# A change to a kernel

A Trainium2 kernel in raw Bass. Each change is traced through the code before it is run; then its result is given, and at the end why.

## The kernel

This version passes the check below. Parts that the changes do not touch are left out, as marked.

~~~python
import numpy as np
import concourse.bass as bass
from concourse import mybir
from contextlib import ExitStack
fp32 = mybir.dt.float32
bf16 = mybir.dt.bfloat16
fp16 = mybir.dt.float16
i32 = mybir.dt.int32
u32 = mybir.dt.uint32
ALU = mybir.AluOpType
ACT = mybir.ActivationFunctionType
AX = mybir.AxisListType
N, D = 625, 256
NT, TP = 5, 125
KC = D // 128
# ... lines 16 to 19 left out
NG = ET // EG
# ... lines 21 to 23 left out
NE, HID = 8, 682
HH = HID // 2
HC = 3
# ... lines 27 to 40 stand in the diff
            return ctx.enter_context(nc.sbuf_tensor(name, shape, dt))
        def sem(name):
            return ctx.enter_context(nc.semaphore(name))
# ... lines 44 to 52 left out
        NLATE = 5
        late_flat = W13[:, NE - NLATE:NE, :, :].rearrange("p e k n -> p (e k n)")
# ... lines 55 to 57 left out
        X = late_flat[0:TP, 6624:7904].rearrange("p (i n) -> p i n", i=NT)
        cnt = late_flat[0:TP, 7904:11029].rearrange("p (i n) -> p i n", i=NT)
        edgesg = late_flat[0:NG, 7904:7904 + EG * TP].bitcast(i32)
# ... lines 61 to 68 stand in the diff
        rope = CM[0:TP, 1250:1890].rearrange("p (k i c) -> p k i c", k=2, i=NT)
        yat = CM[0:TP, 1890:2402].rearrange("p (u n) -> p u n", u=2)
# ... lines 71 to 82 stand in the diff
        QKV_MEM = sb("QKV_MEM", [128, 3140])
# ... lines 84 to 91 stand in the diff
        srcf = ER[0:TP, 160:320]
        dstrel = ER[0:TP, 320:1120].rearrange("p (b t) -> p b t", b=NT)
        dsti = ER[0:TP, 1120:1280].bitcast(i32)
        srci = ER[0:TP, 1280:1440].bitcast(i32)
        iota16 = ER[0:TP, 1440:1756].bitcast(fp16)[:, 0:N]
        xnT = sb("xnT", [128, KC, N])
# ... lines 98 to 103 stand in the diff
        bqk = sb("bqk", [128, 4])
        ln2r = sb("ln2r", [TP, D])
        ln2 = ln2r[:, :]
        cf = sb("cf", [128, 128 + 160])
# ... lines 108 to 113 stand in the diff
        identb = cbf[0:TP, 256:256 + TP]
        causal = cbf[0:TP, 384:384 + TP]
        powm = sb("powm", [TP, 80])
        st = sb("st", [TP, NT, 6])
        mv = sb("mv", [TP, NT, 2])
        v_eps = sb("v_eps", [TP, 2 * NT])
        rstd = sb("rstd", [TP, 2 * NT])
# ... lines 121 to 125 left out
        crow = sb("crow", [1, 512])
        rr = sb("rr", [1, 920])
        rangei = sb("rangei", [1, 2, NT], i32)
        mn = sb("mn", [TP, 20])
        den = sb("den", [TP, 20])
        rd = sb("rd", [TP, 4])
        mn2 = sb("mn2", [TP, 20])
# ... lines 133 to 145 stand in the diff
            sem(n) for n in ("var1", "rstd1", "xn_done", "xnT_ps", "xnT_done"))
        bq_scaled, qk_ps, qk_done, vs_ps, vs_copied, vs_done = (
            sem(n) for n in ("bq_scaled", "qk_ps", "qk_done", "vs_ps", "vs_copied", "vs_done"))
        gmm_done, gmm_ps, range_done = sem("gmm_done"), sem("gmm_ps"), sem("range_done")
# ... lines 150 to 160 left out
        h_done, hT_ps, hT_done, qkv_ps, qkr_done, vc_done, qkT_ps, qkT_done, qkr_used = (
            sem(n) for n in ("h_done", "hT_ps", "hT_done", "qkv_ps", "qkr_done", "vc_done", "qkT_ps",
                             "qkT_done", "qkr_used"))
        qkv_used = sem("qkv_used")
        S2_ps, max2_done, exp2_done, ET_ps, ET_done, AV2_done, y_done, O2_used = (
            sem(n) for n in ("S2_ps", "max2_done", "exp2_done", "ET_ps", "ET_done", "AV2_done",
                             "y_done", "O2_used"))
# ... lines 168 to 184 stand in the diff
            sp.dma_start(X, x.rearrange("(i p) c -> p i c", p=TP)).then_inc(ld_x, 16)
            sp.dma_start(cf[:, :], c_f32).then_inc(ld_const, 16)
            sp.dma_start(edgesg, edge_groups).then_inc(ld_edges, 16)
            sp.dma_start(crow[:, :], c_row).then_inc(ld_edges, 16)
# ... lines 189 to 200 left out
            sp.dma_start(rope, c_rope).then_inc(ld_const, 16)
            sp.dma_start(wqkv, w_ffn_qkv).then_inc(ld_ffn, 16)
            sp.dma_start(wo[:, :, :], w_ffn_o).then_inc(ld_ffn, 16)
            sp.dma_start(wr[:, :, :], w_router).then_inc(ld_ffn, 16)
# ... lines 205 to 215 stand in the diff
            sp.wait_ge(M2_done, 1)
            for e in range(NE):
                for j in range(2):
                    sp.dma_start(W2[:, e, HC * j:HC * j + 2, :],
                                 w2[e, HH * j:HH * j + 256, :].rearrange("(k p) d -> p k d", p=128)
# ... lines 221 to 242 stand in the diff
            def link(ins):
                steps[0] += 1
                ins.then_inc(link_pool, 1)
# ... lines 246 to 254 stand in the diff
            nc.gpsimd.tensor_scalar(bqk[:, 0:2], bqk[:, 0:2], -1.0 / 8.0, 0.0, ALU.mult, ALU.add).then_inc(bq_scaled, 1)
            pool.wait_ge(wmean_done, 1)
            wk3 = wkv.rearrange("p k (h c) -> p (k h) c", c=C)
            nc.gpsimd.tensor_tensor(wk3, wk3, wmean[:, :].unsqueeze(2).to_broadcast([128, 32, C]),
                                    ALU.subtract).then_inc(wkv_centred, 1)
# ... lines 260 to 278 left out
            for i in range(NT):
                kk = kvc[0:TP, i, 0:512].rearrange("p (h c) -> p h c", c=C)
                nc.gpsimd.tensor_tensor(kk, kk, rkv[:, i, :].unsqueeze(2).to_broadcast([TP, MH, C]),
                                        ALU.mult).then_inc(kv_normed, 1)
            mask(NT - 1)
            pool.wait_ge(varg, 1)
# ... lines 285 to 315 stand in the diff
                act.wait_ge(xnT_ps, i + 1)
                nc.scalar.copy(xnT[:, :, i * TP:(i + 1) * TP],
                               ps[:, i % 2, 0:256].rearrange("p (k n) -> p k n", k=KC)[:, :, 0:TP]).then_inc(xnT_done, 1)
            act.wait_ge(bq_scaled, 1)
            for j in range(8):
                m, (a, b) = j // 2, HALVES[j % 2]
                act.wait_ge(qk_ps, j + 1)
                nc.scalar.activation(gqkT[:, m, a:b], ps[:, 2 + j % 4, 0:b - a], ACT.Identity,
                                     bias=bqk[:, m:m + 1], scale=-0.125 if m < 2 else 1.0).then_inc(qk_done, 1)
# ... lines 325 to 393 left out
            def ffn_ET(n):
# ... lines 395 to 398 left out
                nc.scalar.copy(AT[:, n % 2, 0:i + 1, :],
                               flat(4)[0:TP, 0:640].rearrange("p (j n) -> p j n", j=NT)[:, 0:i + 1, 0:TP]).then_inc(ET_done, 1)
            def ffn_yT(i):
# ... lines 402 to 407 stand in the diff
                if n >= 3:
                    act.wait_ge(ET_ps, n - 2)
                w = TP * (i + 1)
                nc.scalar.activation(E[:, n % 3, 0:w], flat(2 * (n % 2))[0:TP, 0:w], ACT.Exp,
                                     bias=mn2[:, n:n + 1], scale=1.0,
# ... lines 413 to 430 stand in the diff
            def silu(s, j):
# ... lines 432 to 434 left out
                nc.scalar.activation(sl[:, j, :], ps[:, 2 * j, 0:HH], ACT.Silu).then_inc(silu_done, 1)
            def hT_copy(s, j):
# ... lines 437 to 443 stand in the diff
            silu(0, 1)
            with act.Fori(0, iters) as m:
# ... lines 446 to 454 left out
        def _(pe):
            def two_transposes(bank, rows, src_parts=TP):
                for k in range(KC):
                    ins = nc.tensor.transpose(ps[:, bank, 128 * k:128 * k + src_parts],
                                              rows[:, 128 * k:128 * (k + 1)], ident[0:src_parts, 0:src_parts])
                return ins
# ... lines 461 to 486 left out
            def zeros(start):
                nc.tensor.matmul(big, zero16[:, 0:128], zero16, start=start, stop=not start)
                return nc.tensor.matmul(small, zero16[:, 0:128], zero16[:, 0:N - 512], start=start, stop=not start)
# ... lines 490 to 507 left out
            def mix_kv(i):
                if i >= 2:
                    pe.wait_ge(sq_done, i - 1)
                for j in range(2):
                    for k in range(KC):
                        ins = nc.tensor.matmul(ps[0:TP, 2 + 2 * (i % 2) + j, :], xnT[:, k, i * TP:(i + 1) * TP],
# ... lines 514 to 520 stand in the diff
                    pe.wait_ge(vs_copied, i - 1)
                for k in range(KC):
# ... lines 523 to 647 left out
            def ffn_T(n):
# ... lines 649 to 654 stand in the diff
                ins.then_inc(ET_ps, 1)
# ... lines 656 to 664 left out
            def ffn_yT(i):
                pe.wait_ge(y_done, i + 1)
                if i:
                    pe.wait_ge(x2_done, i)
                two_transposes(7, yat[:, i % 2, :]).then_inc(yT_ps, 1)
            def ffn_wo(i):
                pe.wait_ge(yT_done, i + 1)
                if i:
                    pe.wait_ge(x2_done, i)
                for k in range(KC):
# ... lines 675 to 680 stand in the diff
                    pe.wait_ge(exp2_done, n - 1)
# ... lines 682 to 700 left out
                if n >= 2:
# ... lines 702 to 740 stand in the diff
                for g in range(2):
                    for k in range(KC):
# ... lines 743 to 767 left out
            pe.wait_ge(x2_done, NT)
            pe.wait_ge(ld_w, 16 * (NE - NLATE))
# ... lines 770 to 783 stand in the diff
                    e = expert(s)
# ... lines 785 to 791 stand in the diff
                    down(s - 1, e_last)
            gT(2 * iters, 0)
            down(2 * iters, expert(2 * iters))
        @block.vector
        def _(dve):
            steps = [0]
            def link(ins):
                steps[0] += 1
                ins.then_inc(link_dve, 1)
                dve.wait_ge(link_dve, steps[0])
# ... lines 802 to 855 left out
            for b in range(NT):
                first = dve.value_load(rangei[0:1, 0, b:b + 1], min_val=0, max_val=NG - 1)
                last = dve.value_load(rangei[0:1, 1, b:b + 1], min_val=1, max_val=NG)
                with dve.Fori(first, last) as gi:
                    done = dve.snap(seq, min_val=0, max_val=NT * ET)
                    r = ring[:, bass.ds(dve.snap(slot, min_val=0, max_val=SLOTS - 1), 1), :, :].rearrange("p a k n -> p (a k) n")
                    for k in range(EG):
# ... lines 863 to 865 left out
                        nc.vector.tensor_scalar(r[:, k, 640:768], iota16[:, 0:128],
                                                dstrel[:, b, bass.ds(EG * gi + k, 1)], None,
                                                ALU.is_equal).then_inc(oh_built, 1)
# ... lines 869 to 871 left out
# ... lines 872 to 878 stand in the diff
                                                  1.0 / N, None, ALU.mult)
# ... lines 880 to 884 left out
            def gnn_weigh(n):
                dve.wait_ge(exp_done, n + 1)
                nc.vector.tensor_tensor_reduce(out=E[:, n % 3, :], in0=E[:, n % 3, :], in1=cnt[:, n // 4, :], scale=1.0,
                                               scalar=0.0, op0=ALU.mult, op1=ALU.add,
                                               accum_out=den[:, n:n + 1]).then_inc(A_done, 1)
# ... lines 890 to 958 left out
            def ffn_y(i):
# ... lines 960 to 962 left out
                nc.vector.tensor_tensor(yat[:, i % 2, :].rearrange("p (h c) -> p h c", c=C),
                                        ps[0:TP, 6, 0:256].rearrange("p (h c) -> p h c", c=C),
                                        rd[:, :].unsqueeze(2).to_broadcast([TP, H, C]), ALU.mult).then_inc(y_done, 1)
                dve.wait_ge(y_done, i + 1)
                dve.sem_inc(O2_used, 1)
# ... lines 968 to 1080 stand in the diff
        return w.T.reshape(k // 128, 128, n).transpose(1, 0, 2)
# ... lines 1082 to 1090 left out
    ident = np.eye(128, dtype=np.float32)
    c_f32 = np.zeros((128, 288), np.float32)
# ... lines 1093 to 1099 stand in the diff
    c_bf[:, 0:128] = r[:, None] < r[None, :]
# ... lines 1101 to 1106 left out
    c_rope = np.stack([np.concatenate([cos, cos], 1), np.concatenate([-sin, sin], 1)])
    c_row = np.zeros((1, 512), np.float32)
# ... lines 1109 to 1115 left out
    return dict(
# ... lines 1117 to 1133 left out
        c_f32=c_f32,
        c_bf16=c_bf.astype(bf),
# ... lines 1136 to 1141 stand in the diff
    from concourse.bass_utils import run_bass_kernel_spmd as _run
# ... lines 1143 to 1149 left out
~~~

## The check

Each version is built for the chip and then run in the instruction-level simulator with its race detector on. The run must end, and the outputs must be finite and agree with the reference within bounds. A version can fail by a data race, a semaphore race, a deadlock, NaN or inf, wrong values, a read of memory that it has not written, or a refusal by the build. The simulator fills memory that was never written with NaN and refuses most reads of bytes that still belong to an earlier tile. The race detector takes semaphore waits and drains, with what follows from them, as order. Queue order serves between TensorE's matmuls and transposes, except in the row-tile case below; on another engine it does not order a compute instruction's write after an earlier compute instruction's read, whatever the distance. It also counts as data races, when nothing orders them, two engines on one PSUM bank and 32-partition quadrant, reads included; two matmuls from different row tiles of one tiling mode into one bank and quadrant; and two Pool instructions in which different Q7 cores both read or both write the same 16 partitions, the cores being counted from each operand's start partition. A wait on an engine's compute instruction covers its earlier compute instructions. Most reads of SBUF or PSUM bytes last written under another tensor's name are refused, padding included.

## Change 1, to the kernel above

~~~diff
--- before.py
+++ after.py
@@ -27,14 +27,17 @@
 HCW = (128, 128, HH - 256)
 MAXB = 17
 NB = MAXB + 1
+CAP = 640
+RW = D + 2
+XROWS = NE * CAP + 128
 EPS = 1e-5
 EPS_RMS = 1e-6
 BIG = 1e30
 def build(nc, x, edge_groups, edge_src, edge_dst, w_gnn, b_gnn_qk, b_gnn_vs, w_mix_kv, w_mix_q,
           w_mix_out, rows, w_ffn_qkv, w_ffn_o, ln1_col, w_router, w13, w2, c_f32, c_bf16, c_iota,
-          c_rope, c_row, out):
-    xg = nc.dram_tensor("xg_scratch", (NB * 128, D), fp32, kind="Internal").ap()
-    yg = nc.dram_tensor("yg_scratch", (MAXB * 128, D), fp32, kind="Internal").ap()
+          c_rope, c_row, c_pad, out):
+    xg = nc.dram_tensor("xg_scratch", (XROWS, RW), fp32, kind="Internal").ap()
+    acc = nc.dram_tensor("acc_scratch", (N + 128, D), fp32, kind="Internal").ap()
     ctx = ExitStack()
     with ctx:
         def sb(name, shape, dt=fp32):
@@ -61,8 +64,8 @@
         dbd = late_flat[:, 11029:11541].rearrange("p (e n) -> p e n", e=4)
         bvs = late_flat[0:TP, 11541:12053]
         M2 = late_flat[:, 12053:12565].rearrange("p (k n) -> p k n", k=KC)
-        zrow = late_flat[:, 12565:12821]
-        rowv = late_flat[0:TP, 12821:13589].rearrange("p (k n) -> p k n", k=3)
+        pad = late_flat[:, 12565:12565 + RW]
+        rowv = late_flat[0:TP, 12823:13591].rearrange("p (k n) -> p k n", k=3)
         gamma, beta, bout = (rowv[:, k, :] for k in range(3))
         CM = sb("CM", [128, 4352])
         AT = CM[0:TP, 0:1250].rearrange("p (u j n) -> p u j n", u=2, j=NT)
@@ -71,12 +74,11 @@
         yT = CM[:, 2402:2902].rearrange("p (u k n) -> p u k n", u=2, k=KC)
         wqkv = CM[:, 2902:3926].rearrange("p (k n) -> p k n", k=KC)
         zero16 = CM[:, 3926:4182].bitcast(fp16)
-        xblk = CM[:, 0:512].rearrange("p (u n) -> p u n", u=2)
-        xTb = CM[:, 512:1024].rearrange("p (u k n) -> p u k n", u=2, k=KC)
-        gb = CM[:, 1024:1024 + 4 * HH].rearrange("p (u j n) -> p u j n", u=2, j=2)
-        hTb = CM[:, 2390:2390 + 768].rearrange("p (j k n) -> p j k n", j=2, k=HC)
-        yb = CM[:, 3158:3158 + 512].rearrange("p (u n) -> p u n", u=2)
-        sl = CM[:, 3670:3670 + 2 * HH].rearrange("p (j n) -> p j n", j=2)
+        xblk = CM[:, 0:2 * RW].rearrange("p (u n) -> p u n", u=2)
+        xTb = CM[:, 516:1028].rearrange("p (u k n) -> p u k n", u=2, k=KC)
+        gb = CM[:, 1028:1028 + 4 * HH].rearrange("p (u j n) -> p u j n", u=2, j=2)
+        hTb = CM[:, 2392:2392 + 768].rearrange("p (j k n) -> p j k n", j=2, k=HC)
+        sl = CM[:, 3160:3160 + 2 * HH].rearrange("p (j n) -> p j n", j=2)
         NEARLY = 3
         ring = W13[:, 0:NEARLY, :, :].rearrange("p e k n -> p (e k n)")[0:TP, 0:SLOTS * EG * 384].bitcast(fp16)
         ring = ring.rearrange("p (s k n) -> p s k n", s=SLOTS, k=EG)
@@ -84,8 +86,7 @@
         QKT = QKV_MEM[:, 0:1875].rearrange("p (m n) -> p m n", m=3)
         Vc = QKV_MEM[0:TP, 1875:1875 + 640].rearrange("p (i n) -> p i n", i=NT)
         qkr = QKV_MEM[0:TP, 2515:2515 + 384]
-        Y1 = QKV_MEM[0:TP, 0:1280].rearrange("p (i n) -> p i n", i=NT)
-        Y2 = QKV_MEM[0:TP, 1280:2560].rearrange("p (i n) -> p i n", i=NT)
+        yb = QKV_MEM[:, 0:512].rearrange("p (u n) -> p u n", u=2)
         ER = sb("ER", [128, 1888])
         E = ER[0:TP, 0:1875].rearrange("p (s n) -> p s n", s=3)
         dstf = ER[0:TP, 0:160]
@@ -98,6 +99,7 @@
         xn = sb("xn", [TP, NT, D])
         x1 = sb("x1", [TP, NT, D])
         hrow = sb("hrow", [TP, NT, D])
+        rowbuf = hrow[:, :, :].rearrange("p i n -> p (i n)")[:, 0:4 * RW].rearrange("p (u k n) -> p u k n", u=2, k=2)
         wo = sb("wo", [128, KC, D])
         wr = sb("wr", [128, KC, NE])
         ln1c = sb("ln1c", [128, KC])
@@ -108,6 +110,8 @@
         ident = cf[:, 0:128]
         iota8 = cf[0:TP, 128:136]
         thr = cf[0:TP, 136:141]
+        ids = cf[0:TP, 141:146]
+        region = cf[0:TP, 146:154]
         cbf = sb("cbf", [128, 4 * 128], bf16)
         tri = cbf[0:TP, 0:TP]
         ones = cbf[0:TP, 128:128 + TP]
@@ -133,13 +137,16 @@
         den2 = sb("den2", [TP, 20])
         rt = sb("rt", [TP, 864])
         rti = sb("rti", [TP, 64], u32)
-        blki = sb("blki", [1, 32], i32)
+        blki = sb("blki", [1, 2 * NB + 4], i32)
+        slot_w = sb("slot_w", [128, 2])
+        slot_id = sb("slot_id", [128, 2], i32)
         ps = ctx.enter_context(nc.psum_tensor("ps", [128, 8, 512], fp32))
         def flat(b, n=1024):
             return ps[:, b:b + (n + 511) // 512, :].rearrange("p b n -> p (b n)")[:, 0:n]
         ld_x, ld_const, ld_edges, ld_gnn, ld_mix, ld_ffn, ld_rows = (
             sem(n) for n in ("ld_x", "ld_const", "ld_edges", "ld_gnn", "ld_mix", "ld_ffn", "ld_rows"))
-        ld_w, ld_late, xg_zeroed = sem("ld_w"), sem("ld_late"), sem("xg_zeroed")
+        ld_w, ld_late, xg_emptied = sem("ld_w"), sem("ld_late"), sem("xg_emptied")
+        ld_pad, acc_emptied, acc_stored = sem("ld_pad"), sem("acc_emptied"), sem("acc_stored")
         link_dve, link_pool = sem("link_dve"), sem("link_pool")
         consts_set = sem("consts_set")
         var1, rstd1, xn_done, xnT_ps, xnT_done = (
@@ -168,17 +175,25 @@
         yT_ps, yT_done, wo_ps, x2_done = (sem(n) for n in ("yT_ps", "yT_done", "wo_ps", "x2_done"))
         ms3, r3, flat_done, flatT_ps, flatT_done, logit_ps = (
             sem(n) for n in ("ms3", "r3", "flat_done", "flatT_ps", "flatT_done", "logit_ps"))
-        rmax_done, rexp_done, sel_done, rank_ps, blk_done, slot_done, scattered = (
-            sem(n) for n in ("rmax_done", "rexp_done", "sel_done", "rank_ps", "blk_done", "slot_done",
-                             "scattered"))
+        rmax_done, rexp_done, sel_done, rank_ps, rank_used, blk_done, slot_done = (
+            sem(n) for n in ("rmax_done", "rexp_done", "sel_done", "rank_ps", "rank_used", "blk_done",
+                             "slot_done"))
+        scattered = [sem("scattered0"), sem("scattered1")]
         xblk_ld = [sem("xblk_ld0"), sem("xblk_ld1")]
-        y_stored, last_y_stored, y_free = sem("y_stored"), sem("last_y_stored"), sem("y_free")
+        y_added, last_y_added, y_free = sem("y_added"), sem("last_y_added"), sem("y_free")
+        y_seen = sem("y_seen")
         mxT_ps, mxT_done, ab_ps, silu_done, g_done, gT_ps, gT_copied, y_ps, y_copied = (
             sem(n) for n in ("mxT_ps", "mxT_done", "ab_ps", "silu_done", "g_done", "gT_ps",
                              "gT_copied", "y_ps", "y_copied"))
-        y_gathered, out_done, out_stored = sem("y_gathered"), sem("out_done"), sem("out_stored")
+        res_done, meta_done, out_stored = sem("res_done"), sem("meta_done"), sem("out_stored")
         block = ctx.enter_context(nc.Block())
         MIX_OUT = (9, 11, 13, 15, 17)
+        FT_BANK = (5, 5, 7, 0, 2)
+        LG_BANK = (5, 5, 1, 1, 3)
+        def R(i, a, n):
+            return rt[:, 64 * (i + 1) + a:64 * (i + 1) + a + n]
+        def sel_of(i):
+            return rt[:, 840 + 4 * i:844 + 4 * i].bitcast(bf16)
         HALVES = ((0, 313), (313, 625))
         @block.sync
         def _(sp):
@@ -205,11 +220,11 @@
             sp.dma_start(ln1c[:, :], ln1_col).then_inc(ld_ffn, 16)
             for e in range(NEARLY, NE - NLATE):
                 sp.dma_start(W13[:, e, :, :], w13[:, e, :, :]).then_inc(ld_w, 16)
-            sp.wait_ge(consts_set, 3)
-            sp.dma_start(xg.rearrange("(p j) c -> p j c", p=128),
-                         zrow.unsqueeze(1).to_broadcast([128, NB, D])).then_inc(xg_zeroed, 16)
-            sp.dma_start(yg.rearrange("(p j) c -> p j c", p=128),
-                         zrow.unsqueeze(1).to_broadcast([128, MAXB, D])).then_inc(xg_zeroed, 16)
+            sp.dma_start(pad, c_pad).then_inc(ld_pad, 16)
+            sp.wait_ge(ld_pad, 16)
+            sp.dma_start(xg.rearrange("(j p) c -> p j c", p=128),
+                         pad.unsqueeze(1).to_broadcast([128, XROWS // 128, RW])).then_inc(xg_emptied, 16)
+            sp.dma_start(acc[N:N + 128, :], pad[:, 0:D]).then_inc(acc_emptied, 16)
             sp.wait_ge(cnt_ps, NT)
             for e in range(NEARLY):
                 sp.dma_start(W13[:, e, :, :], w13[:, e, :, :]).then_inc(ld_w, 16)
@@ -221,22 +236,32 @@
                                  ).then_inc(ld_late, 16)
                     sp.dma_start(W2[0:HCW[2], e, HC * j + 2, :],
                                  w2[e, HH * j + 256:HH * (j + 1), :]).then_inc(ld_late, 16)
+            sp.wait_ge(xg_emptied, 16)
+            sp.wait_ge(acc_emptied, 16)
             sp.wait_ge(var2, 1)
             for e in range(NE - NLATE, NE):
                 sp.dma_start(W13[:, e, :, :], w13[:, e, :, :]).then_inc(ld_late, 16)
-            sp.wait_ge(scattered, 16 * 2 * NT)
+            for i in range(NT):
+                sp.wait_ge(res_done, i + 1)
+                sp.dma_start(acc[i * TP:(i + 1) * TP, :], x1[:, i, :]).then_inc(acc_stored, 16)
+            def rows_of(s):
+                return sp.value_load(blki[0:1, bass.ds(s + NB, 1)], min_val=0, max_val=NE * CAP)
             sp.wait_ge(blk_done, 1)
-            iters = sp.value_load(blki[0:1, NB:NB + 1], min_val=1, max_val=(MAXB - 1) // 2)
-            sp.dma_start(xblk[:, 0, :], xg[0:128, :]).then_inc(xblk_ld[0], 16)
-            sp.dma_start(xblk[:, 1, :], xg[128:256, :]).then_inc(xblk_ld[1], 16)
+            iters = sp.value_load(blki[0:1, 2 * NB:2 * NB + 1], min_val=1, max_val=(MAXB - 1) // 2)
+            first, second = rows_of(0), rows_of(1)
+            sp.wait_ge(scattered[0], 32 * 3)
+            sp.wait_ge(scattered[1], 32 * 2)
+            sp.dma_start(xblk[:, 0, :], xg[bass.ds(first, 128), :]).then_inc(xblk_ld[0], 16)
+            sp.dma_start(xblk[:, 1, :], xg[bass.ds(second, 128), :]).then_inc(xblk_ld[1], 16)
             with sp.Fori(0, iters) as m:
                 for u, s in ((0, 2 * m + 1), (1, 2 * m + 2)):
+                    row = rows_of(s + 1)
                     sp.wait_ge(mxT_ps, s)
-                    sp.dma_start(xblk[:, u, :], xg[bass.ds(s * 128 + 128, 128), :]).then_inc(xblk_ld[u], 16)
-            for i in range(NT):
-                sp.wait_ge(out_done, i + 1)
-                sp.dma_start(out.rearrange("(i p) c -> p i c", p=TP)[:, i, :], x1[:, i, :]).then_inc(out_stored, 16)
-            sp.wait_ge(out_stored, 16 * NT)
+                    sp.wait_ge(meta_done, s)
+                    sp.dma_start(xblk[:, u, :], xg[bass.ds(row, 128), :]).then_inc(xblk_ld[u], 16)
+            sp.wait_ge(last_y_added, 16)
+            sp.dma_start(out, acc[0:N, :]).then_inc(out_stored, 16)
+            sp.wait_ge(out_stored, 16)
         @block.gpsimd
         def _(pool):
             steps = [0]
@@ -246,9 +271,8 @@
                 pool.wait_ge(link_pool, steps[0])
             nc.gpsimd.memset(powm[:, :], -0.5).then_inc(consts_set, 1)
             nc.gpsimd.memset(zero16, 0.0).then_inc(consts_set, 1)
-            nc.gpsimd.memset(zrow, 0.0).then_inc(consts_set, 1)
             nc.gpsimd.memset(dbd, 0.0).then_inc(consts_set, 1)
-            pool.wait_ge(consts_set, 4)
+            pool.wait_ge(consts_set, 3)
             pool.wait_ge(var1, 1)
             nc.gpsimd.tensor_tensor(rstd[:, 0:NT], v_eps[:, 0:NT], powm[:, 0:NT], ALU.pow).then_inc(rstd1, 1)
             pool.wait_ge(ld_gnn, 48)
@@ -285,31 +309,39 @@
             nc.gpsimd.tensor_tensor(rstd[:, 0:NT], v_eps[:, 0:NT], powm[:, 0:NT], ALU.pow).then_inc(rstdg, 1)
             pool.wait_ge(var2, 1)
             nc.gpsimd.tensor_tensor(rstd[:, :], v_eps[:, :], powm[:, 0:2 * NT], ALU.pow).then_inc(r2, 1)
-            pool.wait_ge(ms3, 1)
-            nc.gpsimd.tensor_tensor(rstd[:, 0:NT], v_eps[:, 0:NT], powm[:, 0:NT], ALU.pow).then_inc(r3, 1)
-            pool.wait_ge(slot_done, 1)
-            pool.wait_ge(xg_zeroed, 32)
-            for k in range(2):
-                for i in range(NT):
+            def scatter(i):
+                pool.wait_ge(slot_done, i + 1)
+                pool.wait_ge(xg_emptied, 16)
+                for k in range(2):
                     nc.gpsimd.indirect_dma_start(
-                        xg, bass.IndirectOffsetOnAxis(rti[:, 40 + 5 * k + i:41 + 5 * k + i], 0),
-                        hrow[:, i, :], None).then_inc(scattered, 16)
+                        xg, bass.IndirectOffsetOnAxis(rti[:, 40 + 2 * i + k:41 + 2 * i + k], 0),
+                        rowbuf[:, i % 2, k, :], None).then_inc(scattered[i % 2], 16)
+            for i in range(NT):
+                pool.wait_ge(ms3, i + 1)
+                nc.gpsimd.tensor_tensor(rstd[:, i:i + 1], v_eps[:, i:i + 1], powm[:, i:i + 1], ALU.pow).then_inc(r3, 1)
+                if i:
+                    scatter(i - 1)
+                if i < NT - 1:
+                    nc.gpsimd.tensor_tensor(x1[:, i, :], x1[:, i, :], xn[:, i, :], ALU.add).then_inc(res_done, 1)
+            scatter(NT - 1)
+            nc.gpsimd.tensor_tensor(x1[:, NT - 1, :], x1[:, NT - 1, :], xn[:, NT - 1, :], ALU.add).then_inc(res_done, 1)
             pool.wait_ge(blk_done, 1)
-            iters = pool.value_load(blki[0:1, NB:NB + 1], min_val=1, max_val=(MAXB - 1) // 2)
+            iters = pool.value_load(blki[0:1, 2 * NB:2 * NB + 1], min_val=1, max_val=(MAXB - 1) // 2)
+            pool.wait_ge(acc_stored, 16 * NT)
+            pool.wait_ge(acc_emptied, 16)
+            def add_rows(u):
+                pool.sem_inc(y_seen, 1)
+                return nc.gpsimd.indirect_dma_start(
+                    acc, bass.IndirectOffsetOnAxis(slot_id[:, u:u + 1], 0), yb[:, u, :], None,
+                    compute_op=ALU.add)
             with pool.Fori(0, iters) as m:
                 for u, s in ((0, 2 * m), (1, 2 * m + 1)):
                     pool.wait_ge(y_copied, s + 2)
-                    pool.dma_start(yg[bass.ds(s * 128, 128), :], yb[:, u, :]).then_inc(y_stored, 16)
-                    pool.wait_ge(y_stored, 16 * s + 16)
+                    add_rows(u).then_inc(y_added, 16)
+                    pool.wait_ge(y_added, 16 * s + 16)
                     pool.sem_inc(y_free, 1)
             pool.wait_ge(y_copied, 2 * iters + 2)
-            pool.dma_start(yg[bass.ds(iters * 256, 128), :], yb[:, 0, :]).then_inc(last_y_stored, 16)
-            pool.wait_ge(last_y_stored, 16)
-            for i in range(NT):
-                for k, Y in ((0, Y1), (1, Y2)):
-                    nc.gpsimd.indirect_dma_start(
-                        Y[:, i, :], None, yg,
-                        bass.IndirectOffsetOnAxis(rti[:, 40 + 5 * k + i:41 + 5 * k + i], 0)).then_inc(y_gathered, 16)
+            add_rows(0).then_inc(last_y_added, 16)
         @block.scalar
         def _(act):
             for i in range(NT):
@@ -402,6 +434,14 @@
                 act.wait_ge(yT_ps, i + 1)
                 nc.scalar.copy(yT[:, i % 2, :, :],
                                ps[:, 7, 0:256].rearrange("p (k n) -> p k n", k=KC)[:, :, 0:TP]).then_inc(yT_done, 1)
+            def flatT_copy(i):
+                act.wait_ge(flatT_ps, i + 1)
+                nc.scalar.copy(xnT[:, :, i * TP:(i + 1) * TP],
+                               ps[:, FT_BANK[i], 0:256].rearrange("p (k n) -> p k n", k=KC)[:, :, 0:TP]).then_inc(flatT_done, 1)
+            def router_exp(i):
+                act.wait_ge(rmax_done, i + 1)
+                nc.scalar.activation(R(i, 16, 8), R(i, 8, 8), ACT.Exp, bias=R(i, 52, 1),
+                                     accum_out=R(i, 53, 1)).then_inc(rexp_done, 1)
             for n in range(20):
                 i = n // 4
                 act.wait_ge(max2_done, n + 1)
@@ -413,18 +453,20 @@
                                      accum_out=den2[:, n:n + 1]).then_inc(exp2_done, 1)
                 if n >= 2:
                     ffn_ET(n - 2)
-                if n % 4 == 3 and 7 <= n < 19:
+                if n % 4 == 3 and n >= 7:
                     ffn_yT(i - 1)
+                if n % 4 == 2 and n >= 10:
+                    flatT_copy(i - 2)
+                if n % 4 == 0 and n >= 12:
+                    router_exp(i - 3)
             ffn_ET(18)
-            ffn_yT(3)
             ffn_ET(19)
-            ffn_yT(NT - 1)
-            for i in range(NT):
-                act.wait_ge(flatT_ps, i + 1)
-                nc.scalar.copy(xnT[:, :, i * TP:(i + 1) * TP],
-                               ps[:, i % 2, 0:256].rearrange("p (k n) -> p k n", k=KC)[:, :, 0:TP]).then_inc(flatT_done, 1)
-            act.wait_ge(rmax_done, 1)
-            nc.scalar.activation(rt[:, 64:104], rt[:, 64:104], ACT.Exp).then_inc(rexp_done, 1)
+            router_exp(2)
+            flatT_copy(3)
+            ffn_yT(4)
+            router_exp(3)
+            flatT_copy(4)
+            router_exp(4)
             def xT_copy(s, u):
                 act.wait_ge(mxT_ps, s + 1)
                 nc.scalar.copy(xTb[:, u, :, :], ps[:, 7, 0:256].rearrange("p (k n) -> p k n", k=KC)).then_inc(mxT_done, 1)
@@ -437,7 +479,7 @@
                 act.wait_ge(gT_ps, 2 * s + j + 1)
                 nc.scalar.copy(hTb[:, j, :, :], ps[:, 4 + j, 0:384].rearrange("p (k n) -> p k n", k=HC)).then_inc(gT_copied, 1)
             act.wait_ge(blk_done, 1)
-            iters = act.value_load(blki[0:1, NB:NB + 1], min_val=1, max_val=(MAXB - 1) // 2)
+            iters = act.value_load(blki[0:1, 2 * NB:2 * NB + 1], min_val=1, max_val=(MAXB - 1) // 2)
             xT_copy(0, 0)
             silu(0, 0)
             xT_copy(1, 1)
@@ -514,7 +556,7 @@
                                                wkv[:, k, 512 * j:512 * (j + 1)], start=(k == 0), stop=(k == KC - 1))
                 ins.then_inc(kv_ps, 1)
             pe.wait_ge(range_done, 1)
-            pe.wait_ge(consts_set, 4)
+            pe.wait_ge(consts_set, 3)
             count(0)
             for i in range(NT):
                 if i >= 2:
@@ -649,6 +691,8 @@
                 pe.wait_ge(exp2_done, n + 1)
                 if n >= 1:
                     pe.wait_ge(ET_done, n)
+                if n == 16:
+                    pe.wait_ge(rank_used, 2)
                 for j in range(n // 4 + 1):
                     ins = nc.tensor.transpose(flat(4)[0:TP, 128 * j:128 * j + TP], E[:, n % 3, TP * j:TP * (j + 1)],
                                               ident[0:TP, 0:TP])
@@ -675,6 +719,27 @@
                     ins = nc.tensor.matmul(ps[0:TP, 7, 256:512], yT[:, i % 2, k, :], wo[:, k, :],
                                            start=(k == 0), stop=(k == KC - 1))
                 ins.then_inc(wo_ps, 1)
+            def flatT(i):
+                pe.wait_ge(flat_done, i + 1)
+                two_transposes(FT_BANK[i], rowbuf[:, i % 2, 0, :]).then_inc(flatT_ps, 1)
+            def logits(i):
+                pe.wait_ge(flatT_done, i + 1)
+                if i:
+                    pe.wait_ge(rank_used, i)
+                for k in range(KC):
+                    ins = nc.tensor.matmul(ps[0:TP, LG_BANK[i], 256:256 + NE], xnT[:, k, i * TP:(i + 1) * TP],
+                                           wr[:, k, :], start=(k == 0), stop=(k == KC - 1))
+                ins.then_inc(logit_ps, 1)
+            def rank(i):
+                pe.wait_ge(sel_done, i + 1)
+                for j in range(i + 1):
+                    ins = nc.tensor.matmul(ps[0:TP, LG_BANK[i], 272:272 + NE], tri if j == i else ones, sel_of(j),
+                                           start=(j == 0), stop=(j == i))
+                if i == NT - 1:
+                    for j in range(NT):
+                        ins = nc.tensor.matmul(ps[0:TP, LG_BANK[i], 288:288 + NE], ones, sel_of(j), start=(j == 0),
+                                               stop=(j == NT - 1))
+                ins.then_inc(rank_ps, 1)
             for n in range(20):
                 i, h = n // 4, n % 4
                 if n >= 2:
@@ -702,39 +767,32 @@
                     ffn_T(n - 2)
                 if n >= 3:
                     ffn_AV(n - 3)
+                if n >= 12 and h == 0:
+                    rank(i - 3)
+                if h == 3 and 11 <= n < 19:
+                    logits(i - 2)
+                if n >= 10 and h == 2:
+                    flatT(i - 2)
+                if n >= 7 and h == 3:
+                    ffn_yT(i - 1)
                 if n >= 8 and h == 0:
-                    ffn_yT(i - 2)
-                if n >= 8 and h == 2:
                     ffn_wo(i - 2)
             ffn_T(18)
             ffn_AV(17)
+            logits(2)
+            ffn_wo(3)
             ffn_T(19)
-            ffn_yT(3)
             ffn_AV(18)
+            rank(2)
             ffn_AV(19)
-            ffn_wo(3)
+            flatT(3)
             ffn_yT(4)
+            logits(3)
             ffn_wo(4)
-            for i in range(NT):
-                pe.wait_ge(flat_done, i + 1)
-                if i >= 2:
-                    pe.wait_ge(flatT_done, i - 1)
-                two_transposes(i % 2, hrow[:, i, :]).then_inc(flatT_ps, 1)
-            for i in range(NT):
-                pe.wait_ge(flatT_done, i + 1)
-                for k in range(KC):
-                    ins = nc.tensor.matmul(ps[0:TP, 2, NE * i:NE * (i + 1)], xnT[:, k, i * TP:(i + 1) * TP], wr[:, k, :],
-                                           start=(k == 0), stop=(k == KC - 1))
-            ins.then_inc(logit_ps, 1)
-            pe.wait_ge(sel_done, 1)
-            sel = rt[:, 840:860].bitcast(bf16).rearrange("p (i e) -> p i e", i=NT)
-            for i in range(NT):
-                for j in range(i + 1):
-                    nc.tensor.matmul(ps[0:TP, 3, NE * i:NE * (i + 1)], tri if j == i else ones, sel[:, j, :],
-                                     start=(j == 0), stop=(j == i))
-            for j in range(NT):
-                ins = nc.tensor.matmul(ps[0:TP, 3, 64:64 + NE], ones, sel[:, j, :], start=(j == 0), stop=(j == NT - 1))
-            ins.then_inc(rank_ps, 1)
+            rank(3)
+            flatT(4)
+            logits(4)
+            rank(4)
             def up_gate(s, u, j, e):
                 if not isinstance(s, int):
                     pe.wait_ge(g_done, 2 * s + j - 1)
@@ -770,14 +828,14 @@
             pe.wait_ge(ld_late, 16 * (4 * NE + NLATE))
             nc.tensor.matmul(ps[:, 4, :], zero16[:, 0:128], zero16, start=True, stop=True)
             nc.tensor.matmul(ps[:, 5, :], zero16[:, 0:128], zero16, start=True, stop=True)
-            iters = pe.value_load(blki[0:1, NB:NB + 1], min_val=1, max_val=(MAXB - 1) // 2)
+            iters = pe.value_load(blki[0:1, 2 * NB:2 * NB + 1], min_val=1, max_val=(MAXB - 1) // 2)
             pe.wait_ge(xblk_ld[0], 16)
-            two_transposes(7, xblk[:, 0, :], 128).then_inc(mxT_ps, 1)
+            two_transposes(7, xblk[:, 0, 0:D], 128).then_inc(mxT_ps, 1)
             e0 = expert(0)
             pe.wait_ge(mxT_done, 1)
             up_gate(0, 0, 0, e0)
             pe.wait_ge(xblk_ld[1], 16)
-            two_transposes(7, xblk[:, 1, :], 128).then_inc(mxT_ps, 1)
+            two_transposes(7, xblk[:, 1, 0:D], 128).then_inc(mxT_ps, 1)
             up_gate(0, 0, 1, e0)
             with pe.Fori(0, iters) as m:
                 for u, s in ((1, 2 * m + 1), (0, 2 * m + 2)):
@@ -785,7 +843,7 @@
                     pe.wait_ge(mxT_done, s + 1)
                     up_gate(s, u, 0, e)
                     pe.wait_ge(xblk_ld[1 - u], 16 * m + 32)
-                    two_transposes(7, xblk[:, 1 - u, :], 128).then_inc(mxT_ps, 1)
+                    two_transposes(7, xblk[:, 1 - u, 0:D], 128).then_inc(mxT_ps, 1)
                     gT(s - 1, 1 - u)
                     up_gate(s, u, 1, e)
                     e_last = expert(s - 1)
@@ -872,7 +930,7 @@
             dve.wait_ge(cnt_done, 2 * NT)
             def mix_dbd():
                 dve.wait_ge(dots_ps, 1)
-                dve.wait_ge(consts_set, 4)
+                dve.wait_ge(consts_set, 3)
                 for r in (0, 64):
                     ins = nc.vector.tensor_scalar(dbd[r:r + 64, :, r:r + 64],
                                                   ps[r:r + 64, 7, :].rearrange("p (e n) -> p e n", e=4)[:, :, r:r + 64],
@@ -968,113 +1026,122 @@
             def ffn_x2(i):
                 dve.wait_ge(wo_ps, i + 1)
                 nc.vector.tensor_tensor(xn[:, i, :], ps[0:TP, 7, 256:512], xn[:, i, :], ALU.add).then_inc(x2_done, 1)
+                dve.wait_ge(x2_done, i + 1)
+                link(nc.vector.tensor_tensor_reduce(out=rt[:, 400:656], in0=xn[:, i, :], in1=xn[:, i, :], scale=1.0 / D,
+                                                    scalar=0.0, op0=ALU.mult, op1=ALU.add, accum_out=rt[:, 30 + i:31 + i]))
+                nc.vector.tensor_scalar(v_eps[:, i:i + 1], rt[:, 30 + i:31 + i], EPS_RMS, None, ALU.add).then_inc(ms3, 1)
+            def flat_rows(i):
+                if i >= 2:
+                    dve.wait_ge(scattered[i % 2], 32 * (i // 2))
+                dve.wait_ge(r3, i + 1)
+                for k in range(2):
+                    ins = nc.vector.scalar_tensor_tensor(out=rowbuf[:, i % 2, k, 0:D], in0=xn[:, i, :],
+                                                         scalar=rstd[:, i:i + 1], in1=ln2, op0=ALU.mult, op1=ALU.mult)
+                    if k == 0:
+                        ins.then_inc(flat_done, 1)
+                nc.vector.tensor_copy(rowbuf[:, i % 2, :, D + 1:D + 2],
+                                      ids[:, i:i + 1].unsqueeze(1).to_broadcast([TP, 2, 1]))
+            def top2(i):
+                dve.wait_ge(logit_ps, i + 1)
+                link(nc.vector.tensor_copy(R(i, 0, 8), ps[0:TP, LG_BANK[i], 256:256 + NE]))
+                link(nc.vector.max(out=R(i, 8, 8), in_=R(i, 0, 8)))
+                nc.vector.tensor_scalar(R(i, 52, 1), R(i, 8, 1), -1.0, None, ALU.mult).then_inc(rmax_done, 1)
+                link(nc.vector.max_index(out=rti[:, 8 * i:8 * i + 8], in_max=R(i, 8, 8), in_values=R(i, 0, 8)))
+                link(nc.vector.tensor_copy(R(i, 24, 2), rti[:, 8 * i:8 * i + 2]))
+                oh = R(i, 32, 16).rearrange("p (k e) -> p k e", k=2)
+                link(nc.vector.tensor_tensor(oh, iota8.unsqueeze(1).to_broadcast([TP, 2, NE]),
+                                             R(i, 24, 2).unsqueeze(2).to_broadcast([TP, 2, NE]), ALU.is_equal))
+                nc.vector.tensor_tensor(sel_of(i), oh[:, 0, :], oh[:, 1, :], ALU.add).then_inc(sel_done, 1)
+            def slots(i):
+                dve.wait_ge(rexp_done, i + 1)
+                link(nc.vector.tensor_scalar(R(i, 26, 1), R(i, 53, 1), 1e-9, 1.0, ALU.mult, ALU.add))
+                link(nc.vector.tensor_tensor(R(i, 26, 1), R(i, 26, 1), R(i, 17, 1), ALU.add))
+                link(nc.vector.reciprocal(R(i, 27, 1), R(i, 26, 1)))
+                nc.vector.tensor_copy(rowbuf[:, i % 2, 0, D:D + 1], R(i, 27, 1))
+                nc.vector.tensor_tensor(rowbuf[:, i % 2, 1, D:D + 1], R(i, 27, 1), R(i, 17, 1), ALU.mult)
+                dve.wait_ge(rank_ps, i + 1)
+                oh = R(i, 32, 16).rearrange("p (k e) -> p k e", k=2)
+                nc.vector.tensor_tensor(R(i, 54, 8), ps[0:TP, LG_BANK[i], 272:272 + NE], region, ALU.add).then_inc(rank_used, 1)
+                dve.wait_ge(rank_used, i + 1)
+                link(nc.vector.tensor_tensor(oh, oh, R(i, 54, 8).unsqueeze(1).to_broadcast([TP, 2, NE]), ALU.mult))
+                link(nc.vector.tensor_reduce(R(i, 28, 2), oh, AX.X, ALU.add))
+                nc.vector.tensor_copy(rti[:, 40 + 2 * i:42 + 2 * i], R(i, 28, 2)).then_inc(slot_done, 1)
             for n in range(20):
                 i = n // 4
                 dve.wait_ge(S2_ps, n + 1)
                 nc.vector.tensor_reduce(mn2[:, n:n + 1], flat(2 * (n % 2))[0:TP, 0:TP * (i + 1)], AX.X, ALU.max,
                                         negate=True).then_inc(max2_done, 1)
-                if n % 4 == 3 and n > 4:
+                if n % 4 == 2 and n >= 6:
                     ffn_y(i - 1)
-                if n % 4 == 3 and n >= 11:
+                if n % 4 == 0 and n >= 8:
                     ffn_x2(i - 2)
+                if n % 4 == 1 and n >= 9:
+                    flat_rows(i - 2)
+                if n % 4 == 3 and n >= 11 and n < 19:
+                    top2(i - 2)
+                if n % 4 == 0 and n >= 12:
+                    slots(i - 3)
+            top2(2)
+            ffn_x2(3)
+            slots(2)
+            flat_rows(3)
             ffn_y(4)
-            ffn_x2(3)
+            top2(3)
             ffn_x2(4)
-            dve.wait_ge(x2_done, NT)
-            for i in range(NT):
-                ins = nc.vector.tensor_tensor_reduce(out=hrow[:, i, :], in0=xn[:, i, :], in1=xn[:, i, :], scale=1.0 / D,
-                                                     scalar=0.0, op0=ALU.mult, op1=ALU.add, accum_out=rt[:, 30 + i:31 + i])
-            link(ins)
-            nc.vector.tensor_scalar(v_eps[:, 0:NT], rt[:, 30:35], EPS_RMS, None, ALU.add).then_inc(ms3, 1)
-            dve.wait_ge(r3, 1)
-            for i in range(NT):
-                nc.vector.scalar_tensor_tensor(out=hrow[:, i, :], in0=xn[:, i, :], scalar=rstd[:, i:i + 1], in1=ln2,
-                                               op0=ALU.mult, op1=ALU.mult).then_inc(flat_done, 1)
-            dve.wait_ge(logit_ps, 1)
-            dve.wait_ge(qkT_ps, NT)
-            def t3(a, n=NE):
-                return rt[:, a:a + NT * n].rearrange("p (i e) -> p i e", i=NT)
-            def bc(a):
-                return rt[:, a:a + NT].unsqueeze(2).to_broadcast([TP, NT, NE])
-            lg = ps[0:TP, 2, 0:40].rearrange("p (i e) -> p i e", i=NT)
-            link(nc.vector.tensor_reduce(rt[:, 35:40], lg, AX.X, ALU.max))
-            nc.vector.tensor_tensor(t3(64), lg, bc(35), ALU.subtract).then_inc(rmax_done, 1)
-            dve.wait_ge(rexp_done, 1)
-            link(nc.vector.tensor_reduce(rt[:, 40:45], t3(64), AX.X, ALU.add))
-            link(nc.vector.reciprocal(rt[:, 40:45], rt[:, 40:45]))
-            link(nc.vector.tensor_tensor(t3(64), t3(64), bc(40), ALU.mult))
-            for i in range(NT):
-                ins = nc.vector.max(out=rt[:, 104 + 8 * i:112 + 8 * i], in_=rt[:, 64 + 8 * i:72 + 8 * i])
-            link(ins)
-            for i in range(NT):
-                ins = nc.vector.max_index(out=rti[:, 8 * i:8 * i + 8], in_max=rt[:, 104 + 8 * i:112 + 8 * i],
-                                          in_values=rt[:, 64 + 8 * i:72 + 8 * i])
-            link(ins)
-            link(nc.vector.tensor_copy(rt[:, 144:184], rti[:, 0:40]))
-            top, idx = t3(104), t3(144)
-            io = iota8.unsqueeze(1).to_broadcast([TP, NT, NE])
-            nc.vector.tensor_tensor(t3(184), io, idx[:, :, 0:1].to_broadcast([TP, NT, NE]), ALU.is_equal)
-            link(nc.vector.tensor_tensor(t3(224), io, idx[:, :, 1:2].to_broadcast([TP, NT, NE]), ALU.is_equal))
-            nc.vector.tensor_tensor(rt[:, 840:860].bitcast(bf16).rearrange("p (i e) -> p i e", i=NT), t3(184), t3(224),
-                                    ALU.add).then_inc(sel_done, 1)
-            link(nc.vector.tensor_tensor(rt[:, 45:50], top[:, :, 0], top[:, :, 1], ALU.add))
-            link(nc.vector.tensor_scalar(rt[:, 45:50], rt[:, 45:50], 1e-9, None, ALU.add))
-            link(nc.vector.reciprocal(rt[:, 45:50], rt[:, 45:50]))
-            nc.vector.tensor_tensor(rt[:, 50:55], top[:, :, 0], rt[:, 45:50], ALU.mult)
-            nc.vector.tensor_tensor(rt[:, 55:60], top[:, :, 1], rt[:, 45:50], ALU.mult)
-            dve.wait_ge(rank_ps, 1)
-            tot = ps[0:TP, 3, 64:72]
-            link(nc.vector.tensor_tensor(rt[:, 264:304].rearrange("p (e k) -> p e k", e=NE),
-                                         tot.unsqueeze(2).to_broadcast([TP, NE, 5]),
-                                         thr.unsqueeze(1).to_broadcast([TP, NE, 5]), ALU.is_gt))
-            link(nc.vector.tensor_reduce(rt[:, 304:312], rt[:, 264:304].rearrange("p (e k) -> p e k", e=NE), AX.X, ALU.add))
-            link(nc.vector.tensor_tensor_scan(rt[:, 312:320], cf[0:TP, 160:168], rt[:, 304:312], 0.0,
-                                              ALU.mult, ALU.add))
-            link(nc.vector.tensor_tensor(rt[:, 320:328], rt[:, 312:320], rt[:, 304:312], ALU.subtract))
-            link(nc.vector.tensor_scalar(rt[:, 320:328], rt[:, 320:328], 128.0, None, ALU.mult))
-            link(nc.vector.tensor_tensor(t3(328), ps[0:TP, 3, 0:40].rearrange("p (i e) -> p i e", i=NT),
-                                         rt[:, 320:328].unsqueeze(1).to_broadcast([TP, NT, NE]), ALU.add))
-            nc.vector.tensor_tensor(t3(184), t3(184), t3(328), ALU.mult)
-            link(nc.vector.tensor_tensor(t3(224), t3(224), t3(328), ALU.mult))
-            nc.vector.tensor_reduce(rt[:, 370:375], t3(184), AX.X, ALU.add)
-            link(nc.vector.tensor_reduce(rt[:, 375:380], t3(224), AX.X, ALU.add))
-            nc.vector.tensor_copy(rti[:, 40:50], rt[:, 370:380]).then_inc(slot_done, 1)
+            slots(3)
+            flat_rows(4)
+            top2(4)
+            slots(4)
+            tot = ps[0:1, LG_BANK[NT - 1], 288:288 + NE]
+            blks, upto = rr[:, 700:708], rr[:, 708:716]
+            link(nc.vector.tensor_tensor(rr[:, 640:680].rearrange("p (e k) -> p e k", e=NE),
+                                         tot.unsqueeze(2).to_broadcast([1, NE, 5]),
+                                         thr[0:1, :].unsqueeze(1).to_broadcast([1, NE, 5]), ALU.is_gt))
+            link(nc.vector.tensor_reduce(blks, rr[:, 640:680].rearrange("p (e k) -> p e k", e=NE), AX.X, ALU.add))
+            link(nc.vector.tensor_tensor_scan(upto, cf[0:1, 160:168], blks, 0.0, ALU.mult, ALU.add))
             e_of = rr[:, 720:720 + NB * NE].rearrange("p (g e) -> p g e", g=NB)
-            link(nc.vector.tensor_tensor(e_of, rt[0:1, 312:320].unsqueeze(1).to_broadcast([1, NB, NE]),
+            e_blk = rr[:, 0:NB * NE].rearrange("p (g e) -> p g e", g=NB)
+            link(nc.vector.tensor_tensor(e_of, upto.unsqueeze(1).to_broadcast([1, NB, NE]),
                                          crow[:, 480:480 + NB].unsqueeze(2).to_broadcast([1, NB, NE]), ALU.is_le))
-            link(nc.vector.tensor_reduce(rr[:, 880:880 + NB], e_of, AX.X, ALU.add))
-            link(nc.vector.tensor_scalar(rr[:, 880:880 + NB], rr[:, 880:880 + NB], float(NE - 1), None, ALU.min))
-            link(nc.vector.tensor_tensor(rr[:, 910:918], rt[0:1, 319:320].to_broadcast([1, 8]), crow[:, 500:508], ALU.is_gt))
-            link(nc.vector.tensor_reduce(rr[:, 880 + NB:881 + NB], rr[:, 910:918], AX.X, ALU.add))
-            nc.vector.tensor_copy(blki[:, 0:NB + 1], rr[:, 880:881 + NB]).then_inc(blk_done, 1)
+            nc.vector.tensor_tensor(rr[:, 600:608], upto[:, 7:8].to_broadcast([1, 8]), crow[:, 500:508], ALU.is_gt)
+            link(nc.vector.tensor_tensor(e_blk, e_of, blks.unsqueeze(1).to_broadcast([1, NB, NE]), ALU.mult))
+            nc.vector.tensor_reduce(rr[:, 200:200 + NB], e_of, AX.X, ALU.add)
+            nc.vector.tensor_reduce(rr[:, 236:237], rr[:, 600:608], AX.X, ALU.add)
+            link(nc.vector.tensor_reduce(rr[:, 240:240 + NB], e_blk, AX.X, ALU.add))
+            link(nc.vector.tensor_tensor(rr[:, 240:240 + NB], crow[:, 480:480 + NB], rr[:, 240:240 + NB], ALU.subtract))
+            link(nc.vector.tensor_scalar(rr[:, 240:240 + NB], rr[:, 240:240 + NB], 128.0, None, ALU.mult))
+            link(nc.vector.scalar_tensor_tensor(out=rr[:, 218:218 + NB], in0=rr[:, 200:200 + NB], scalar=float(CAP),
+                                                in1=rr[:, 240:240 + NB], op0=ALU.mult, op1=ALU.add))
+            nc.vector.tensor_scalar(rr[:, 200:200 + NB], rr[:, 200:200 + NB], float(NE - 1), None, ALU.min)
+            link(nc.vector.tensor_scalar(rr[:, 218:218 + NB], rr[:, 218:218 + NB], float(NE * CAP), None, ALU.min))
+            nc.vector.tensor_copy(blki[:, 0:2 * NB + 1], rr[:, 200:201 + 2 * NB]).then_inc(blk_done, 1)
             dve.wait_ge(blk_done, 1)
             def gate(s, u, j):
                 dve.wait_ge(silu_done, 2 * s + j + 1)
                 nc.vector.tensor_tensor(gb[:, u, j, :], ps[:, 2 * j + 1, 0:HH], sl[:, j, :], ALU.mult).then_inc(g_done, 1)
-            iters = dve.value_load(blki[0:1, NB:NB + 1], min_val=1, max_val=(MAXB - 1) // 2)
+            iters = dve.value_load(blki[0:1, 2 * NB:2 * NB + 1], min_val=1, max_val=(MAXB - 1) // 2)
             dve.sem_inc(y_copied, 1)
             dve.sem_inc(y_free, 2)
             def y_copy(s, u):
                 dve.wait_ge(y_ps, s + 1)
                 dve.wait_ge(y_free, s + 1)
-                nc.vector.tensor_copy(yb[:, u, :], ps[:, 6, 0:D]).then_inc(y_copied, 1)
+                nc.vector.tensor_scalar(yb[:, u, :], ps[:, 6, 0:D], slot_w[:, u:u + 1], None,
+                                        ALU.mult).then_inc(y_copied, 1)
+            def meta(u, s):
+                dve.wait_ge(y_free, s + 1)
+                dve.wait_ge(xblk_ld[u], s // 2 * 16 + 16 if isinstance(s, int) else 16 * m + 16 + 16 * (1 - u))
+                nc.vector.tensor_copy(slot_w[:, u:u + 1], xblk[:, u, D:D + 1])
+                nc.vector.tensor_copy(slot_id[:, u:u + 1], xblk[:, u, D + 1:D + 2]).then_inc(meta_done, 1)
             gate(0, 0, 0)
             gate(0, 0, 1)
+            meta(0, 0)
             with dve.Fori(0, iters) as m:
                 for u, s in ((1, 2 * m + 1), (0, 2 * m + 2)):
                     gate(s, u, 0)
                     gate(s, u, 1)
+                    meta(u, s)
                     y_copy(s - 1, 1 - u)
             y_copy(2 * iters, 0)
-            for i in range(NT):
-                ins = nc.vector.tensor_tensor(x1[:, i, :], x1[:, i, :], xn[:, i, :], ALU.add)
-            link(ins)
-            for i in range(NT):
-                dve.wait_ge(y_gathered, 16 * 2 * NT)
-                link(nc.vector.scalar_tensor_tensor(out=x1[:, i, :], in0=Y1[:, i, :], scalar=rt[:, 50 + i:51 + i],
-                                                    in1=x1[:, i, :], op0=ALU.mult, op1=ALU.add))
-                nc.vector.scalar_tensor_tensor(out=x1[:, i, :], in0=Y2[:, i, :], scalar=rt[:, 55 + i:56 + i],
-                                               in1=x1[:, i, :], op0=ALU.mult, op1=ALU.add).then_inc(out_done, 1)
 def laid_out(a):
     def cols(w):
         n, k = w.shape
@@ -1093,7 +1160,11 @@
     c_f32[:, 0:128] = ident
     c_f32[:, 128:136] = np.arange(8)
     c_f32[:, 136:141] = np.arange(5) * 128
+    c_f32[:, 141:146] = np.arange(128)[:, None] + TP * np.arange(NT)
+    c_f32[:, 146:154] = CAP * np.arange(NE)
     c_f32[:, 160:168] = 1.0
+    c_pad = np.zeros((128, RW), np.float32)
+    c_pad[:, D + 1] = N + np.arange(128)
     bf = mybir.dt.np(bf16)
     r = np.arange(128)
     c_bf = np.zeros((128, 512), np.float32)
@@ -1136,6 +1207,7 @@
         c_iota=np.arange(N).astype(np.float16),
         c_rope=c_rope.reshape(2, NT, TP, C).transpose(2, 0, 1, 3).astype(np.float32),
         c_row=c_row,
+        c_pad=c_pad,
     )
 def kernel(**inputs):
     import concourse.bacc as _bacc
~~~

### Trace

1. The hunks in order.
 - Constants: `CAP=640`, `RW=258`, `XROWS=5248`; DRAM `xg` (5248,258), `acc` (753,256).
 - `pad` replaces `zrow` at 12565..12823; `rowv` moves to 12823..13591.
 - CM: `xblk` 0:516, `xTb` 516:1028, `gb` 1028:2392, `hTb` 2392:3160, `sl` 3160:3842. `yb` moves to QKV_MEM 0:512.
 - `rowbuf` views `hrow` 0:1032; `ids` and `region` in `cf`; `blki` has 40 columns; `slot_w` and `slot_id` are new.
 - Semaphores: `scattered` pair, `y_added`, `meta_done`, `res_done`, `y_seen` and others.
 - SP: pad load, emptying of `xg` and `acc`, stores of x1, block loads by row, one final store.
 - Pool: scatter per tile, residual adds, accumulate DMAs.
 - ACT and PE: router work interleaved with attention through `FT_BANK`, `LG_BANK`.
 - DVE: `flat_rows`, `top2`, `slots`, `meta`, weighted `y_copy`; host constants.

2. Space. `xblk` 2*258=516; `gb` 4*341=1364 ends at 2392; `hTb` 768 ends at 3160; `sl` 682 ends at 3842, below `zero16` at 3926. `rowv` ends at 13591; five experts' W13 give 5*2*1364=13640 if a row is 1364 wide, so it fits. SBUF growth is small.

3. Do `ids` and `region` collide with the ones at 160:168? 141..146 and 146..154 do not. `blki` copy: `rr[:,200:237]` into 37 columns: experts 0:18, rows 18:36, iters 36. `rows_of(s)` reads s+18; iters reads 36. Consistent. In `rr`, 240:258, 600:608, 640:680, 700:716 and 720:864 are disjoint; `e_blk` is 0:144. Column 236 is written separately from 200:218 and 218:236.

4. The last DVE chain has unlinked writes. `rr[:,600:608]` is unlinked, but the following `e_blk` is linked, and a wait on an instruction covers earlier ones. The reduces into 200 and 236 precede a linked reduce. The `min` into 200:218 precedes a linked `min`, then the copy. All ordered.

5. Are xg rows right? `region` = 640e, rank exclusive through `tri`; slot = 640e+rank. At most 625 per expert, so within 640. Block s of expert e begins at 640e+128*(s-first_e). `e_blk` sums the blocks of finished experts, giving first_e. Past the end, e=8 gives 5120+..., clamped to 5120; rows 5120..5247 exist and are pad. A pad row has x=0, weight 0, id 625+p. Correct. Ids are unique within a block except across tokens: a block holds distinct tokens of one expert, and pad ids are N plus the row within its block of 128. `xg` is laid out `(j p)`, 640 is a multiple of 128, so pads within a block are distinct.

6. `pad` timing. It is loaded into late_flat before W13 late loads; SP waits `xg_emptied` and `acc_emptied` before overwriting. The gap between `ld_ffn` and late_flat has other tenants: 12565..12823 was `zrow` before; now `rowv` begins at 12823. No overlap.

7. Pool adds. `acc` rows come from SP's x1 stores: each waits `res_done`, and Pool waits `acc_stored` 80 and `acc_emptied` 16. `add_rows` in the loop waits `y_added` 16*s+16, so accumulates are serial. The final one follows the wait of the last trip. SP stores `out` after `last_y_added` 16, whose predecessors completed earlier. Indirect accumulate from Pool is SWDGE, which the Trainium skill's DMA page ties accumulation to. Destination ids 625..752 lie in `acc`.

8. `slot_id` reuse. `meta(u,s)` waits `y_free` s+1; `y_free` starts at 2 and gains one per finished add. At s, s+1 means s-1 adds done, i.e. adds 0..s-2. Slot u's previous user is s-2. Covered. For `meta(0,0)`, 2>=1. `y_copy(s-1)` waits `y_free` s: covers adds to s-3, the same buffer's previous. Is `slot_w` read in `y_copy(s-1,1-u)` ordered after its write by `meta(1-u,s-1)`? That write sits on the same DVE queue with `gate` in between. The question is same-engine read after write without a wait: `meta` carries `meta_done` that DVE itself never waits on. Yet `y_copy(s-1)` waits `y_ps` s, by PE, after `gT` after `g_done`. For s-1=0: order is gate(0,0), gate(0,1), meta(0,0), loop: gate(1,0), gate(1,1), meta(1,1), y_copy(0). `y_copy(0)` waits `y_ps` 1, whose `down(0)` comes after `up_gate(1,u,1)`, which waits `g_done` 2*s+j-1 = 2: the completion of gate(0,1), before meta(0,0). `y_free` 1 gives nothing new. `gate(1,*)` waits `silu_done`, possibly following `g_done` of gate(0,*) only. Is there another path through SP? SP waits `meta_done` 1 before loading block 2 into `xblk[0]`, raising `xblk_ld[0]` to 32, on which PE waits for `two_transposes(7, xblk[:,1-u])` before `gT(s-1)`. In trip m=0, u=1, s=1: PE waits `xblk_ld[0]` 16*0+32 = 32, then issues `gT(0)`, then `down(0)`, then `y_ps`. So `meta_done` 1 precedes `y_ps` 1. Closed. For s=2, u=0: PE waits `xblk_ld[1]` 32, SP's load of block 3 after `meta_done` 2, i.e. meta(1,1). Then y_copy(1). Closed.

9. The last: `y_copy(2*iters,0)` after the loop needs meta(0,2*iters). Inside the last trip, `meta(0,2m+2)` precedes `y_copy(2m+1,1)`. The needed path is SP's load following `meta_done` 2*iters+1. In the loop SP waits `meta_done` s only up to 2*iters. PE's tail is `gT(2*iters,0)`, `down(2*iters)`: it waits `g_done`, from gates before the meta. But between meta(0,2*iters) and the last copy stands `y_copy(2*iters-1,1)`, whose `y_copied` increment is waited by Pool, which then adds and raises `y_free`. `y_copy(2*iters)` waits `y_free` 2*iters+1: 2 plus 2*iters-1 adds, i.e. adds 0..2*iters-2. Pool's add of 2*iters-2 waited `y_copied` 2*iters, with one initial: copies 0..2*iters-2, the last of which comes in the last trip's first half, before meta(0,2*iters). So no wait orders this write of `slot_w[:,0:1]` before its read. DVE's own queue has only program order here, and the intervening `y_copy(2*iters-1,1)` is one instruction between. The Trainium skill's Vector engine page says a semaphore or one intervening DVE operation removes a stale per-partition scalar; the check, though, takes semaphore waits and drains, with what follows from them, as order. Here `meta`'s two copies then y_copy(2*iters-1,1) stand between: write slot_w, write slot_id, y_copy, y_copy.

10. `slot_id` for that last meta: read by Pool's `add_rows(0)` after `y_copied` 2*iters+2, the last copy, which covers earlier DVE instructions. Closed. Semaphore `y_copied` has one initial plus 2*iters+1 copies: reachable.

11. WAR of `slot_w[:,u]`: meta(0,2) overwrites slot_w[0] read by `y_copy(0)`. `meta` waits `y_free` 3: add 0 finished, after y_copy(0). Closed; that appears deliberate. `y_seen` is only an increment.

12. Scatters. `flat_rows(i)` waits `scattered[i%2]` 32*(i//2): i=2 needs 32, i=4 needs 64. Tile i-2's scatter waits `slot_done` i-1, from `slots(i-2)`. In the loop, n=9 flat_rows(0), 11 top2(0), 12 slots(0), 13 flat_rows(1), 15 top2(1), 16 slots(1), 17 flat_rows(2) needing scatter(0). Pool order: r3(0); then ms3(1), r3(1), scatter(0). ms3(1) is at n=12 `ffn_x2(1)`. Then ms3(2) at n=16, then scatter(1). flat_rows(3) needs scattered[1] 32: scatter(1) follows r3(2). Pool then waits ms3(3) before scatter(2): ffn_x2(3) precedes slots(2). flat_rows(4) needs scatter(2), which follows ms3(3). No cycle. Does scatter(0) cover the plain `tensor_copy` of id? It precedes slot_done on DVE: covered.

13. PSUM banks. `flatT(0)` at n=10 writes bank 5, where flat(4) with 640 columns spans banks 4 and 5 to column 639, i.e. bank 5 columns 0:128. ET copy for n=9 must have finished; `ffn_T(8)` comes before `flatT` in iteration 10, with i=2, three transposes at 128*j up to 384: bank 4 only. Bank 5 use begins for j=4, i=4, n=16. PE waits `rank_used` 2 there. Are logits(0), n=11, and rank(0), n=12, in bank 5 at 256+; DVE reads it in top2(0) and slots(0). PE `flatT(1)` at n=14 writes bank 5 while DVE may read it? flat_done(2) comes from flat_rows(1) at n=13, after slots(0) at n=12; its wait on r3 and flat_done covers. `logits(i)` waits `rank_used` i; `rank(0)` after sel_done 1. ACT's flatT copy of bank 5: logits waits flatT_done. Closed. n=16's `ffn_T(16)` is called in iteration 18; rank(1) at n=16 precedes. slots(1) at DVE n=16: no cycle.

14. Banks 7, 0, 2, 1, 3 in the tail. `flatT(2)` at n=18 writes bank 7 after ffn_wo; ffn_yT(3) at n=19 writes bank 7, waiting `x2_done` 3 and `y_done` 4; ACT copies flatT(2) at n=18, before its ffn_yT(3) copy. PE's ffn_yT(3) at n=19 writes bank 7 while ACT may still read flatT(2)? PE order at n=19: no logits; S2, ffn_T(17), ffn_AV(16), ffn_yT(3). ffn_T(17) waits `exp2_done` 18 (n=17), before ACT's copy at 18; `ET_done` 17 is ffn_ET(16), run at ACT n=18 before `flatT_copy(2)`. `y_done` 4: `ffn_y(3)` at DVE n=18. S2(19) waits `exp2_done` n-1=18. So nothing found makes flatT_done 3 precede ffn_yT(3). `logits(2)`, which waits flatT_done 3, comes only after n=19.

15. Can another wait help? ffn_yT(3) waits `y_done` 4 and `x2_done` 3. `ffn_AV(16)` has left-out lines, but AV(16) needs ET_done 17, not later. PE could start transposes into bank 7 columns 0:253 before the ACT copy reads the same columns. ACT's `flatT_copy(2)` follows exp2(18) and ffn_ET(16) on the ACT queue, and `ffn_yT(2)` copy earlier; it is 3rd in iteration 18. PE reaches ffn_yT(3) after ET_done 17 with only the transposes of `ffn_T(17)` and AV(16) between. Both the overwrite and the bank conflict stand unless hidden lines wait more.

16. Forecast: the deepest printed fault is the bank 7 reuse in step 14: TensorE writes over flatT(2) with no wait on `flatT_done` 3. Step 9 is a weaker doubt. No deadlock, bound or value fault was found, so a data race is the likely first failure, with the remaining doubt in the left-out wait lines.

Verdict before the run: it fails with a data race (chance of passing: 32 in 100).

### Result

The version failed with a data race.

~~~text
PsumBankConflict: PSUM bank conflict (core 0): PE WRITE(ps) and the earlier Activation READ(ps) both use PSUM bank 7, partitions 0-31, and nothing orders them: the earlier instruction is Activation instruction #226 and engine PE is only synchronized with Activation instructions through #225.
Prior Instruction I-817 : ACT TensorCopy wait:S[flatT_ps]>=3 out=[dt.float32@xnT_set+250:[[1250, 128], [625, 2], [1, 125]]] in=[dt.float32@ps_set+3584:[[4096, 128], [128, 2], [1, 125]]]  update:S[flatT_done]++1
Current Instruction I-2495 :  PE Matmult wait:S[x2_done]>=3 out=[dt.float32@ps_set+3584:[[4096, 128], [1, 125]]] in=[dt.float32@cf_set:[[288, 125], [1, 125]], dt.float32@CM_set+2146:[[4352, 125], [1, 128]]] start_tensor_calc=True stop_tensor_calc=True is_transpose=True tile_size=(128, 128) tile_position=(0, 0) 
~~~

## Trying a fix

Step 14 found this fault. Activation instruction #226 (I-817) is the copy of `flatT(2)`, waiting `flatT_ps` 3; I-2495, with `x2_done` 3, is the transpose of `ffn_yT(3)`. PE is synchronized only through #225. A repair can make that transpose wait for `flatT_done` 3.

~~~diff
--- before.py
+++ after.py
@@ -711,4 +711,6 @@
                 if i:
                     pe.wait_ge(x2_done, i)
+                if i == 3:
+                    pe.wait_ge(flatT_done, 3)
                 two_transposes(7, yat[:, i % 2, :]).then_inc(yT_ps, 1)
             def ffn_wo(i):
~~~

Count 3 arrives when Activation finishes `flatT_copy(2)` at n=18, whose transposes PE issues before n=19, so the wait closes no cycle. `ffn_yT(4)` follows `logits(2)`, which already waits for it. The doubt of step 9 likely closes through a left-out wait of `down` on `y_copied`, since that copy follows the last `meta`. The remaining risk is a later fault in the tail or expert loop that this one hid. Chance of passing: 77 in 100.

The patched version passed the check.

The pass confirms that the added wait for `flatT_done` 3 ended the conflict and that no later fault stopped the simulated run; the patched version was not run on a chip. The patch cures the fault. It gives up only the overlap of the `ffn_yT(3)` transposes with `flatT_copy(2)`. The wait that the forecast supposes in `down` rests on left-out lines, as it says.

## Why change 1 failed

The check, like the Trainium skill's PSUM page, demands an order between two engines that use one PSUM bank and quadrant. Before the change bank 7 held no router rows: `flatT` used banks 0 and 1 after the loop. On a chip the harm would come if the two overlap in time: the page reports `PSUM_COLLISION` and wrong data, and an early write would also replace rows not yet copied.

The trace in hindsight. Step 14 decided it, with step 15 testing the remaining waits. Both leaned partly on left-out lines of `ffn_AV` and the S2 loop; the message settles that none of them covers the copy.

Step 13 is false in "ET copy for n=9 must have finished": `flatT(0)` is issued in PE trip 10, after `ffn_T(8)`, while `ffn_T(9)`, whose output that copy reads, comes only in trip 11. The conclusion stands, since tiles below i=4 use bank 4 only. Step 6 is off by two columns: `zrow` ended at 12821. It also speaks of a gap between `ld_ffn` and `late_flat`, but `ld_ffn` is a semaphore and occupies no columns. Neither point changes its result.

Step 9's doubt over `slot_w` is settled for the simulator: the patched version keeps those lines and passes. Its "So no wait orders this write" is likely false as well. `y_copy(2*iters-1,1)` reads bank 6, which the last `down` writes again, and the patched version has no conflict there, so PE likely waits for that copy in lines left out. The copy follows `meta(0,2*iters)` on DVE, and the last `y_copy` waits for that `down` through `y_ps`, which would cover the write.

To carry over. When router work is interleaved into an attention loop through a table of shared PSUM banks, check for each entry that the next TensorE write to that bank and quadrant is ordered after the other engines' accesses to it, by a wait of its own or one that TensorE met earlier. A wait at the matmul that consumes a copy serves only the TensorE writes issued after it.
